# A change to a kernel

A Trainium2 kernel in raw Bass. Each change is traced through the code before it is run; then its result is given, and at the end why.

## The inputs

From the reference program:

~~~python
kernel_name = 'mk_seq_postln_d1_jaxref_r4_94e149'
~~~

The reference program's inputs, by name, type and shape:

~~~text
L0_attn_x: float32 [16, 1024, 256]
L0_attn_qW: float32 [4, 64, 64]
L0_attn_qb: float32 [4, 64]
L0_attn_kW: float32 [4, 64, 64]
L0_attn_kb: float32 [4, 64]
L0_attn_vW: float32 [4, 64, 64]
L0_attn_vb: float32 [4, 64]
L0_attn_oW: float32 [4, 64, 64]
L0_attn_ob: float32 [4, 64]
L0_attn_J: float32 [256]
L0_ffn_router_w: float32 [16, 256]
L0_ffn_correction_bias: float32 [16]
L0_ffn_gate_w: float32 [16, 256, 64]
L0_ffn_up_w: float32 [16, 256, 64]
L0_ffn_down_w: float32 [16, 64, 256]
L0_ffn_shared_gate_w: float32 [512, 256]
L0_ffn_shared_up_w: float32 [512, 256]
L0_ffn_shared_down_w: float32 [256, 512]
~~~

## The kernel

This version passes the check below. Parts that the changes do not touch are left out, as marked.

~~~python
from contextlib import ExitStack
import concourse.bass as bass
import numpy as np
from concourse import mybir
ALU = mybir.AluOpType
ACT = mybir.ActivationFunctionType
F32 = mybir.dt.float32
F16 = mybir.dt.float16
BF16 = mybir.dt.bfloat16
AX = mybir.AxisListType.X
P = 128
B, T, D = 16, 1024, 256
# ... lines 13 to 17 left out
NTOK = B * T
TB = 512
NTB = NTOK // TB
SUB = TB // P
E, EH, HS = 16, 64, 512
CR, CS = E * EH // P, HS // P
CH = CR + CS
# ... lines 25 to 29 left out
    def step(ins):
        ins.then_inc(S.sem, 1)
# ... lines 32 to 42 left out
        step(V.scalar_tensor_tensor(out=x, in0=x, scalar=-shrink, in1=u, op0=ALU.mult, op1=ALU.mult))
# ... lines 44 to 46 left out
    step(V.scalar_tensor_tensor(out=x, in0=x, scalar=10.0 / 3.0, in1=x, op0=ALU.add, op1=ALU.mult))
    S.wait(dve, rnd, "p2")
    step(V.scalar_tensor_tensor(out=y, in0=x, scalar=5.0, in1=y, op0=ALU.add, op1=ALU.mult))
class Steps:
    def __init__(self, sem, names):
        self.sem, self.at, self.n = sem, {s: i + 1 for i, s in enumerate(names)}, len(names)
    def wait(self, eng, rnd, step):
        eng.wait_ge(self.sem, rnd * self.n + self.at[step])
def small_math(eng, nc, sem):
    count = [0]
    def link(ins):
        ins.then_inc(sem, 1)
        count[0] += 1
        eng.wait_ge(sem, count[0])
    return link, count
def attention(nc, x, qW, qb, kW, kb, vW, vb, oW, ob, J, x1):
    xrows = x.rearrange("b t d -> (b t) d")
    with ExitStack() as ctx:
        def sb(name, shape, dt=F32):
            return ctx.enter_context(nc.sbuf_tensor(name, shape, dt))
        def sem(name):
            return ctx.enter_context(nc.semaphore(name))
# ... lines 69 to 90 left out
        half = sb("half", [P, 2, 2])
# ... lines 92 to 94 left out
        id32 = sb("id32", [P, P])
# ... lines 96 to 102 left out
        base = prob[:, 0:3, :].rearrange("p a b -> p (a b)")
# ... lines 104 to 110 left out
        psS = ctx.enter_context(nc.psum_tensor("psS", [P, 2, T], F32))
        psO = ctx.enter_context(nc.psum_tensor("psO", [P, 2, 512], F32))
        pr = ctx.enter_context(nc.psum_tensor("pr", [P, 2, 512], F32))
# ... lines 114 to 138 left out
        DV_QKV = Steps(sem("dve_qkv"), ["qk", "sq", "n2a", "n2", *RSQRT, "norm", "qhi", "khi", "qlo", "klo", "qdup", "kdup"])
        DV_V = Steps(sem("dve_v"), ["v"])
        DV_LN = Steps(sem("dve_ln"), [f"stats{s}" for s in range(ST)] + [f"mean{s}" for s in range(ST)] + [*RSQRT]
                      + [f"out{s}" for s in range(ST)])
        DV_NORM = Steps(sem("dve_norm"), ["o0", "r0", "m0", "o1", "r1", "m1"])
        DV_OT = Steps(sem("dve_ot"), ["n0", "n1"])
        NW = 6 + 4
        block = ctx.enter_context(nc.Block())
        def each_iteration(eng, prologue, body, tail, batch_end=lambda b, par: None):
# ... lines 148 to 168 left out
        PIECES = {0: "qk a", 1: "qk a", 3: "out 0", 4: "out 0", 6: "qk b", 7: "qk b", 9: "out 1", 10: "out 1", 12: "v", 13: "v"}
        PART = {0: 0, 1: 1, 3: 0, 4: 1, 6: 0, 7: 1, 9: 0, 10: 1, 12: 0, 13: 1}
        @block.sync
        def _(sp):
            sp.dma_start(jrow, J.partition_broadcast(P)).then_inc(j_loaded, 16)
            def load_x(w):
                if not (isinstance(w, int) and w == 0):
                    PL_X.wait(sp, w - 1, "lo")
                sp.dma_start(xt[:], xrows[bass.ds(w * 2 * P, 2 * P), :].rearrange("(k p) d -> p k d", p=P)).then_inc(x_loaded, 16)
            def turn_x(w, k):
                PL_X.wait(sp, w, "lo")
                sp.sem_inc(sp_passed, 1)
                if not (isinstance(w, int) and w < 2):
                    PE_V.wait(sp, w - 2, "v")
                    sp.sem_inc(sp_passed, 1)
                sp.dma_start_transpose(xT[:, k].rearrange("p t k c b -> p (t k c) b"),
                                       x16[:].rearrange("p t k c e r -> p (t k c e r)")).then_inc(x_turned, 16)
            def turn_qk(u, k, par, s):
                DV_QKV.wait(sp, u, "kdup")
                sp.sem_inc(sp_passed, 1)
                sp.dma_start_transpose(qk[:, par, :, :, s * P:s * P + P].rearrange("p m a t -> p (m a) t"),
                                       parts[:, k].rearrange("p m h s d -> p (m h s d)")).then_inc(turned[k], 16)
            def prologue():
                load_x(0)
                for m, v in enumerate((qb, kb, vb, ob)):
                    sp.dma_start(bbase[:, m], v.partition_broadcast(P)).then_inc(w_loaded, 16)
                for j in range(4):
                    for second in range(2):
                        r = 32 * j + DH * second
                        sp.dma_start(wobase[r:r + DH], oW[:, DH * j:DH * j + DH].rearrange("w d o -> d w o")).then_inc(wo_loaded, 16)
                for w in range(5):
                    turn_x(w, w % 2)
                    load_x(w + 1)
                    for u in (2 * w - 2, 2 * w - 1):
                        if u >= 0:
                            turn_qk(u, u % 2, 0, u)
            def body(g, hg, b, par, edge):
# ... lines 206 to 209 left out
                if hg == 0:
                    if edge != "first":
                        sp.wait_ge(x1_stored, b * 16)
                    sp.dma_start(ysb[:, par], token_tiles(xrows, b)).then_inc(y_loaded, 16)
# ... lines 214 to 218 left out
            def store(b, par):
                DV_LN.wait(sp, b, f"out{ST - 1}")
                sp.dma_start(token_tiles(x1, b), ysb[:, par]).then_inc(x1_stored, 16)
            def batch_end(b, par):
                if isinstance(b, int) and b == 0:
                    sp.sem_inc(x1_stored, 16)
                else:
                    store(b - 1, 1 - par)
            def tail():
                store(B - 1, 1)
                sp.wait_ge(x1_stored, 16 * (B + 1))
            each_iteration(sp, prologue, body, tail, batch_end)
        @block.gpsimd
        def _(pool):
            link, count = small_math(pool, nc, pool_setup)
            link(nc.gpsimd.memset(id32[:], 0.0))
            link(nc.gpsimd.affine_select(out=id32[:], in_=id32[:], compare_op=ALU.not_equal, fill=1.0, base=0,
                                         pattern=[[-1, P]], channel_multiplier=1))
            def split_x(w, k):
# ... lines 238 to 250 left out
                G.tensor_tensor(lo, twice, hi, ALU.subtract).then_inc(PL_X.sem, 1)
# ... lines 252 to 256 left out
            link(nc.gpsimd.affine_select(out=rows4[:], in_=rows4[:], compare_op=ALU.is_ge, fill=0.0, base=0,
                                         pattern=[[-32, 4]], channel_multiplier=1))
            link(nc.gpsimd.affine_select(out=rows4[:], in_=rows4[:], compare_op=ALU.is_ge, fill=0.0, base=DH - 1,
                                         pattern=[[32, 4]], channel_multiplier=-1))
# ... lines 261 to 267 left out
            for i in range(4):
                for o in range(4):
# ... lines 270 to 277 left out
                    else:
                        nc.gpsimd.tensor_tensor(bo[:, cols], bo[:, cols], src, ALU.subtract if minus else ALU.add).then_inc(pool_setup, 1)
# ... lines 280 to 306 left out
        def _(act):
            for m, w in enumerate((qW, kW, vW)):
                for half in range(2):
                    act.dma_start(wbase[64 * half:64 * half + 64, m], w.rearrange("w d o -> d w o")).then_inc(w_loaded, 16)
# ... lines 311 to 330 left out
        def _(dve):
# ... lines 332 to 341 left out
            def step(S, ins):
                ins.then_inc(S.sem, 1)
# ... lines 344 to 364 left out
            for i in range(4):
                for o in range(4):
# ... lines 367 to 372 left out
                    else:
                        V.tensor_tensor(bqkv[:, :, cols], bqkv[:, :, cols], src, ALU.add if sgn > 0 else ALU.subtract).then_inc(dve_setup, 1)
# ... lines 375 to 392 left out
            dve.sem_inc(proj_added, 1)
# ... lines 394 to 477 left out
            def prologue():
                for u in range(ST):
                    k, w = u % 2, u // 2
                    if k == 0:
                        scale_of_x(w + 1, (w + 1) % 2)
                        unscale_of_x(w + 1, (w + 1) % 2)
                    take_qk(u, k, w % 2, psS[:, k].rearrange("p (m c) -> p m c", m=2))
                    squares(u)
                    inverse_norms(u)
                    if k:
                        for tile in range(2):
                            take_v(w, tile, w % 2, 0, 2 * w + tile, None)
                    normalise(u, k, 16 * (u // 2) if u > 1 else None)
                    low_parts(u, k)
# ... lines 492 to 535 left out
            def tail():
                turn, divide = norm(4 * B - 1, True)
                for h in range(2):
                    turn(h)
                    divide(h)
                for i in range(NOG):
                    add_proj(2 * B - 1, 1, i)
                ln_stats(B - 1, 1)
                ln_mean(B - 1)
                ln_rstd(B - 1)
                ln_out(B - 1, 1)
            each_iteration(dve, prologue, body, tail)
        @block.tensor
        def _(pe):
            def project(slot, tiles, buf, banks, done, part=None):
                for c in range(4) if part is None else (2 * part, 2 * part + 1):
                    for xp, wp in ((0, 0), (1, 0), (0, 1)):
                        for e in range(2):
                            r = slice(64 * e, 64 * e + 64)
                            mm = pe.matmul(banks[:, e, 0:D], xT[r, buf, xp, tiles[e], c, :], wqkv[r, wp, c, slot, :],
                                           start=(c == 0 and xp == wp), stop=(c == 3 and wp == 1), tile_position=(64 * e, 0),
                                           skip_group_check=True)
                if part != 0:
                    mm.then_inc(done, 1)
            def out_proj(n, hp, i, part):
# ... lines 561 to 564 left out
                for e in range(2):
                    t, r = e ^ part, slice(64 * e, 64 * e + 64)
                    mm = pe.matmul(pr[:, t, 0:D], ot[r, P * (t0 + t):P * (t0 + t) + P], wo[r, hp, :], start=(part == 0),
                                   stop=(part == 1), tile_position=(64 * e, 0), skip_group_check=True)
                mm.then_inc(proj_done if part else proj_half, 1)
            def added(pr, i):
                pe.wait_ge(proj_added, pr * NOG + i + 2)
            def scores(g, hg, par, s, j, first):
# ... lines 573 to 576 left out
                for e in range(2):
                    r = slice(64 * e, 64 * e + 64)
                    mm = pe.matmul(psS[:, n % 2, 512 * e:512 * e + 512], qk[r, par, 1, pair, P * s:P * s + P],
                                   qk[r, par, 0, pair, 512 * h:512 * h + 512], start=True, stop=True, tile_position=(64 * e, 0))
                mm.then_inc(scores_done, 1)
            def pv(g, s, h):
# ... lines 583 to 587 left out
                for j in range(4):
                    mm = pe.matmul(psO[32 * j:32 * j + 32, h, :], vstat[:, s, j].rearrange("p a d -> p (a d)"),
                                   prob[:, (4 * s + 2 * h + j // 2) % 8, 512 * (j % 2):512 * (j % 2) + 512], start=(s == 0), stop=(s == ST - 1),
                                   tile_position=(0, 32 * j))
                mm.then_inc(pv_done, 1)
            def prologue():
                pe.wait_ge(dve_setup, DVE_SETUP)
                for w in range(ST // 2):
                    pe.wait_ge(x_turned, 16 * (w + 1))
                    for k in range(2):
                        if w:
                            DV_QKV.wait(pe, 2 * w - 2 + k, "qk")
                        project(0, (k, k), w % 2, psS[:, k].rearrange("p (m c) -> p m c", m=2), PE_QK.sem)
                    if w:
                        DV_V.wait(pe, 2 * w - 1, "v")
                    project(1, (0, 1), w % 2, pr[:], PE_V.sem)
                for k in range(2):
                    DV_QKV.wait(pe, ST - 2 + k, "qk")
                pe.wait_ge(pool_setup, POOL_SETUP)
            def filler(g, hg, b, edge, slot):
# ... lines 608 to 613 left out
                piece, part = PIECES[slot], PART.get(slot)
                opens = part != 1
                if prep and piece == "qk a":
# ... lines 617 to 619 left out
                    project(0, (0, 0), hg % 2, pr[:], PE_QK.sem, part)
                if prep and piece == "qk b":
# ... lines 622 to 625 left out
                    project(0, (1, 1), hg % 2, pr[:], PE_QK.sem, part)
                if prep and piece == "v":
# ... lines 628 to 631 left out
                    project(1, (0, 1), hg % 2, pr[:], PE_V.sem, part)
# ... lines 633 to 641 left out
            def body(g, hg, b, par, edge):
                first = hg == 0 and edge == "first"
# ... lines 644 to 658 left out
            def tail():
                g = 4 * B - 1
                pv(g, ST - 1, 1)
                for i in range(NOG):
                    added(2 * B - 1, i - 1)
                    for part in range(2):
                        out_proj(2 * B - 1, 1, i, part)
# ... lines 666 to 670 left out
def feed_forward(nc, x1, rw, cb, gw, uw, dw, sgw, suw, sdw, out):
    with ExitStack() as ctx:
        def sb(name, shape, dt=F32):
            return ctx.enter_context(nc.sbuf_tensor(name, shape, dt))
        def ps(name, shape):
            return ctx.enter_context(nc.psum_tensor(name, shape, F32))
        def sem(name):
            return ctx.enter_context(nc.semaphore(name))
        wf = sb("w_f32", [P, 3, CH * D])
        wg, wu = (wf[:, m].rearrange("p (a c h) -> p a c h", a=2, c=CH) for m in (0, 1))
        wd = wf[:, 2].rearrange("p (c o) -> p c o", c=CH)
# ... lines 682 to 687 left out
        unscale = sb("unscale", [P, 3])
        wr = sb("w_router", [P, 2, E])
        sgl = sb("sg_load", [P, CS, D])
        sul = sb("su_load", [P, CS, D])
        sdl = sb("sd_load", [P, 2, HS])
# ... lines 693 to 704 stand in the diff
        xT16 = sb("xT16", [P, 2, 2, 2, TB], F16)
        sc = sb("sc", [P, SUB, E])
        sbias = sb("sbias", [P, SUB, E])
        masked = sb("masked", [P, SUB, E])
        w = sb("w", [P, SUB, E])
# ... lines 710 to 712 left out
        gsum = sb("gsum", [P, SUB, 4])
        gmask = sb("gmask", [P, SUB, 4])
        gpen = sb("gpen", [P, SUB, 4])
        cg = sb("cg", [P, 2, SUB, 4, 4])
# ... lines 717 to 723 stand in the diff
        rstd = sb("rstdb", [P, SUB])
        ru = sb("rub", [P, SUB])
# ... lines 726 to 732 stand in the diff
        pool_setup, pe_setup, dve_setup = sem("fpool_setup"), sem("fpe_setup"), sem("fdve_setup")
        x_loaded = [sem(f"fx_loaded{k}") for k in range(2)]
        stored = sem("stored")
        wmax_all = sem("wmax_all")
        PE_F = Steps(sem("pe_front"), ["x0", "x1", "logits", "comb"])
        AC_F = Steps(sem("act_front"), ["x0", "h0", "x1", "h1", "sigmoid"])
        DV_X = Steps(sem("fdve_x"), ["l0", "l1"])
# ... lines 740 to 752 stand in the diff
        NS = 7
        block = ctx.enter_context(nc.Block())
        def tiles(eng, prologue, main, tail):
            prologue()
            main(0, 0, "first")
            with eng.Fori(0, (NTB - 2) // 2) as h:
                for odd in range(2):
                    main(h * 2 + 1 + odd, 1 - odd, "")
            main(NTB - 1, 1, "last")
            tail()
        def rows(a, i):
            return a[bass.ds(i * TB, TB), :].rearrange("(s p) d -> p s d", p=P)
# ... lines 765 to 771 stand in the diff
                sp.dma_start(xb[:, k], rows(x1, i)).then_inc(x_loaded[k], 16)
            def prologue():
                load(0, 0)
# ... lines 775 to 784 stand in the diff
            def main(i, k, edge):
                if edge != "last":
                    if edge != "first":
                        DV_L.wait(sp, i - 1, "y")
# ... lines 789 to 794 stand in the diff
            tiles(sp, prologue, main, tail)
        @block.gpsimd
        def _(pool):
            link, c = small_math(pool, nc, pool_setup)
# ... lines 799 to 814 stand in the diff
        @block.scalar
        def _(act):
            def front(i, k, what):
                if what < 2:
                    PE_F.wait(act, i, f"x{what}")
                    step(AC_F, nc.scalar.mul(xT[:, k, what, :], psF[:], XS))
                    step(AC_F, nc.scalar.mul(xT16[:, k, 0, what, :], psF[:], XS))
                else:
                    PE_F.wait(act, i, "logits")
                    step(AC_F, nc.scalar.activation(sc[:].rearrange("p s e -> p (s e)"), psF[:, 0:SUB * E], ACT.Sigmoid,
                                                    scale=1.0 / XS))
            def high(i, c, edge):
                if not (edge == "first" and c < 4):
                    act.wait_ge(down_done, i * CH + c - 3)
                DV_C.wait(act, i, last_of(c))
                nc.scalar.copy(hid16[:, c % 4, 0, :], hid[:, c % 2, :]).then_inc(high_done, 1)
            def prologue():
# ... lines 832 to 838 stand in the diff
                act.wait_ge(dve_setup, SCALES)
                for m in range(3):
                    nc.scalar.activation(wh[:, m, 0], wf[:, m], ACT.Identity, scale=wscale[:, m:m + 1]).then_inc(high_setup, 1)
            def main(i, k, edge):
                for c in range(CH):
                    PE_C.wait(act, i, f"gate{c}")
                    if c >= 2:
# ... lines 846 to 852 stand in the diff
                    elif edge != "first":
                        high(i - 1, CH - 1, "")
                    if edge != "last" and c in (4, 5, 7):
                        front(i + 1, 1 - k, (4, 5, 7).index(c))
            tiles(act, prologue, main, lambda: high(NTB - 1, CH - 1, ""))
        @block.vector
# ... lines 859 to 865 stand in the diff
                if n == 0:
                    V.tensor_copy(wr[:], psC[:, 0:2 * E].rearrange("p (a e) -> p a e", a=2)).then_inc(dve_setup, 1)
            def find_maxima(*matrices):
                dve.wait_ge(dve_setup, NS)
                for m in matrices:
                    dve.wait_ge(loads[m], 16 * NLOADS[m])
                    V.tensor_reduce(wmax[:, m:m + 1], wf[:, m], AX, ALU.max, apply_absolute_value=True).then_inc(dve_setup, 1)
            def scale_weights():
                done = MAXIMA
                def link(ins):
                    nonlocal done
                    ins.then_inc(dve_setup, 1)
                    done += 1
                    dve.wait_ge(dve_setup, done)
# ... lines 880 to 890 left out
                for m in range(3):
                    dve.wait_ge(high_setup, m + 1)
                    V.scalar_tensor_tensor(out=wh[:, m, 1], in0=wf[:, m], scalar=wscale[:, m:m + 1], in1=wh[:, m, 0],
                                           op0=ALU.mult, op1=ALU.subtract).then_inc(dve_setup, 1)
# ... lines 895 to 898 left out
            def low(i, c):
                dve.wait_ge(high_done, i * CH + c + 1)
                V.tensor_tensor(hid16[:, c % 4, 1, :], hid[:, c % 2, :], hid16[:, c % 4, 0, :], ALU.subtract).then_inc(low_done, 1)
            def tt(i, name, out_, a, b, op, after=None):
                if after:
                    DV_F.wait(dve, i, after)
                step(DV_F, V.tensor_tensor(out_, a, b, op))
            def router_steps(i, k):
# ... lines 907 to 922 left out
                def s1():
# ... lines 924 to 928 left out
                    DV_F.wait(dve, i, "gall")
                    step(DV_F, V.tensor_reduce(gpen[:], cg[:, 0], AX, ALU.add))
                    DV_F.wait(dve, i, "grank")
                    step(DV_F, V.tensor_scalar(gmask[:], gpen[:], 2.0, None, ALU.is_lt))
                    DV_F.wait(dve, i, "gmask")
# ... lines 934 to 936 left out
                def s2():
                    DV_F.wait(dve, i, "masked")
# ... lines 939 to 941 left out
                    DV_F.wait(dve, i, f"best{SUB - 1}")
                    step(DV_F, V.memset(best[:, :, 4:8], TAKEN))
                def s3():
                    DV_F.wait(dve, i, "spent")
# ... lines 946 to 948 left out
                def s4():
                    DV_F.wait(dve, i, f"taken{SUB - 1}")
                    step(DV_F, V.tensor_scalar(sel[:], sel[:], TAKEN, None, ALU.is_equal))
                    tt(i, "w", w[:], sc[:], sel[:], ALU.mult, "esel")
                    DV_F.wait(dve, i, "w")
                    step(DV_F, V.tensor_reduce(wsum[:], w[:], AX, ALU.add))
                    DV_F.wait(dve, i, "ws")
                    step(DV_F, V.tensor_scalar(wsum[:], wsum[:], 1e-20, None, ALU.add))
                def s5():
                    DV_F.wait(dve, i, "wr")
# ... lines 959 to 981 stand in the diff
                    low(i - 1, CH - 1)
# ... lines 983 to 995 stand in the diff
                step(DV_L, V.scalar_tensor_tensor(out=y[:].rearrange("p s d -> p (s d)"), in0=psD[:].rearrange("p a b -> p (a b)"),
                                                  scalar=unscale[:, 2:3], in1=xb[:, k].rearrange("p s d -> p (s d)"),
                                                  op0=ALU.mult, op1=ALU.add))
            def norm_stats(i):
# ... lines 1000 to 1006 left out
            def norm_out(i):
                rsqrt(dve, V, DV_L, i, f"a{SUB - 1}", rstd[:], mv[:, :, 1], ru[:], 1e-5, 1.0)
                DV_L.wait(dve, i, RSQRT[-1])
                for s in range(SUB):
                    step(DV_L, V.tensor_scalar(y[:, s, :], y[:, s, :], mv[:, s, 0:1], rstd[:, s:s + 1],
                                               ALU.subtract, ALU.mult))
            def prologue():
                low_x(0, 0)
                find_maxima(0)
                for s in router_steps(0, 0):
                    s()
                combine(0, 0)
# ... lines 1019 to 1028 stand in the diff
                        if c == 2:
                            norm_stats(i - 1)
                        if c == 3:
                            norm_out(i - 1)
                    if edge != "last":
                        if c == 6:
                            low_x(i + 1, 1 - k)
                        if c == 7:
                            steps[0]()
                            steps[1]()
                        if c == 8:
                            steps[2]()
                        if c == 9:
                            steps[3]()
                            steps[4]()
                            steps[5]()
                        if c == 10:
                            combine(i + 1, 1 - k)
                if edge != "last":
                    copy_comb(i + 1, 1 - k)
            def tail():
                low(NTB - 1, CH - 1)
# ... lines 1051 to 1057 stand in the diff
            pe.wait_ge(shared_loaded, 16 * 5)
            for a in range(2):
                mm = pe.transpose(psC[:, E * a:E * a + E], rl[0:E, P * a:P * a + P], id32[0:E, 0:E])
            mm.then_inc(pe_setup, 1)
            for src, dst in ((sgl, psG), (sul, psU)):
                for a in range(2):
                    for s in range(CS):
                        mm = pe.transpose(dst[:, a, P * s:P * s + P], src[:, s, P * a:P * a + P], id32[:])
                    mm.then_inc(pe_setup, 1)
            for r in range(2):
                for s in range(CS):
                    mm = pe.transpose(psD[:, r, P * s:P * s + P], sdl[:, r, P * s:P * s + P], id32[:])
                mm.then_inc(pe_setup, 1)
# ... lines 1071 to 1076 stand in the diff
                    mm = pe.transpose(psF[:, P * s:P * s + P], xb[:, k, s, P * a:P * a + P], id32[:])
                step(PE_F, mm)
            def front_logits(i, k):
                AC_F.wait(pe, i, "h1")
                for s in range(SUB):
                    for a in range(2):
# ... lines 1083 to 1091 stand in the diff
                    if name == "gate":
                        if c >= 2:
                            DV_C.wait(pe, i, f"u{c - 2}")
                        elif edge != "first":
                            DV_C.wait(pe, i - 1, f"u{CH - 2 + c}")
                    for a in range(2):
                        for wp, xp in ((0, 0), (0, 1), (1, 0)):
# ... lines 1099 to 1112 stand in the diff
                    pe.wait_ge(dve_setup, SCALES + 3)
                elif c == 0:
                    DV_L.wait(pe, i - 1, "y")
                for s in range(SUB):
                    for hp, wp in ((0, 0), (0, 1), (1, 0)):
                        mm = pe.matmul(psD[:, s // 2, D * (s % 2):D * (s % 2) + D], hid16[:, c % 4, hp, P * s:P * s + P],
                                       wd16[:, wp, c, :], start=(c == 0 and s % 2 == 0 and hp == wp),
                                       stop=(c == CH - 1 and hp == 1), skip_group_check=True)
                mm.then_inc(down_done, 1)
            def prologue():
                pe.wait_ge(dve_setup, NS)
                front_x(0, 0, 0, 0)
                front_x(0, 0, 1, 0)
                front_logits(0, 0)
                front_comb(0, 0)
                pe.wait_ge(dve_setup, SCALES + 2)
            def main(i, k, edge, load):
                for c in range(CH):
                    if c == 0:
                        DV_X.wait(pe, i, "l1")
                    gate_up(i, k, c, edge)
                    if c >= 2:
                        down(i, c - 2, edge == "first")
                    elif edge != "first":
                        down(i - 1, CH - 2 + c, False)
                    if edge != "last":
                        if c in (3, 4):
                            front_x(i + 1, 1 - k, c - 3, load)
                        if c == 6:
                            front_logits(i + 1, 1 - k)
                        if c == 11:
                            front_comb(i + 1, 1 - k)
            prologue()
            main(0, 0, "first", 0)
            with pe.Fori(0, (NTB - 2) // 2) as h:
                for odd in range(2):
                    main(h * 2 + 1 + odd, 1 - odd, "", h + 1)
# ... lines 1150 to 1156 stand in the diff
        "L0_attn_ob", "L0_attn_J", "L0_ffn_router_w", "L0_ffn_correction_bias", "L0_ffn_gate_w", "L0_ffn_up_w",
        "L0_ffn_down_w", "L0_ffn_shared_gate_w", "L0_ffn_shared_up_w", "L0_ffn_shared_down_w"]
def program(nc, ins, out):
    x, qW, qb, kW, kb, vW, vb, oW, ob, J, rw, cb, gw, uw, dw, sgw, suw, sdw = ins
    x1 = nc.dram_tensor("x1", (NTOK, D), F32, kind="Internal").ap()
    attention(nc, x, qW, qb, kW, kb, vW, vb, oW, ob, J, x1)
    feed_forward(nc, x1, rw, cb, gw, uw, dw, sgw, suw, sdw, out.rearrange("b t d -> (b t) d"))
def kernel(**inputs):
# ... lines 1165 to 1168 left out
    for name in _INS:
        a = np.ascontiguousarray(inputs[name])
        arrays[f"in_{name}"] = a
        ins.append(nc.dram_tensor(f"in_{name}", a.shape, mybir.dt.from_np(a.dtype), kind="ExternalInput").ap())
# ... lines 1173 to 1175 left out
~~~

## The check

Each version is built for the chip and then run in the instruction-level simulator with its race detector on. The run must end, and the outputs must be finite and agree with the reference within bounds. A version can fail by a data race, a semaphore race, a deadlock, NaN or inf, wrong values, a read of memory that it has not written, or a refusal by the build. The simulator fills memory that was never written with NaN and refuses most reads of bytes that still belong to an earlier tile. The race detector takes semaphore waits and drains, with what follows from them, as order. Queue order serves between TensorE's matmuls and transposes, except in the row-tile case below; on another engine it does not order a compute instruction's write after an earlier compute instruction's read, whatever the distance. It also counts as data races, when nothing orders them, two engines on one PSUM bank and 32-partition quadrant, reads included; two matmuls from different row tiles of one tiling mode into one bank and quadrant; and two Pool instructions in which different Q7 cores both read or both write the same 16 partitions, the cores being counted from each operand's start partition. A wait on an engine's compute instruction covers its earlier compute instructions. Most reads of SBUF or PSUM bytes last written under another tensor's name are refused, padding included.

## Change 1, to the kernel above

~~~diff
--- before.py
+++ after.py
@@ -693,12 +693,11 @@
         rl = sb("r_load", [P, D])
         cbias = sb("c_bias", [P, E])
         id32 = sb("id32b", [P, P])
-        idb = sb("idb", [P, P], BF16)
         lower = sb("lower", [P, 4, 4])
-        pick = sb("pick", [P, CR, P], BF16)
+        spread = sb("spread", [P, 2, CR, TB])
         xb = sb("xb", [P, 2, SUB, D])
         xT = sb("xTb", [P, 2, 2, TB])
-        cT = sb("cT", [P, 2, TB], BF16)
+        cT = sb("cT", [E, TB])
         sig = sb("sig", [P, 2, TB])
         hid = sb("hid", [P, 2, TB])
         hid16 = sb("hid16", [P, 4, 2, TB], F16)
@@ -717,7 +716,7 @@
         best = sb("best", [P, SUB, 8])
         sel = sb("sel", [P, SUB, E])
         wsum = sb("wsum", [P, SUB])
-        comb = sb("comb", [P, SUB, P], BF16)
+        comb_rows = nc.dram_tensor("comb_rows", [2, E, TB], F32, kind="Internal")
         y = sb("yb", [P, SUB, D])
         st6 = sb("st6b", [P, SUB, 6])
         mv = sb("mvb", [P, SUB, 2])
@@ -726,7 +725,6 @@
         spare = sb("spareb", [P, 1])
         psG, psU, psD = ps("psG", [P, 2, TB]), ps("psU", [P, 2, TB]), ps("psD", [P, 2, TB])
         psC, psF = ps("psC", [P, TB]), ps("psF", [P, TB])
-        psFh = psF[:].bitcast(BF16)
         loads = [sem(n) for n in ("gate_loaded", "up_loaded", "down_loaded")]
         shared_loaded = sem("shared_loaded")
         high_setup = sem("high_setup")
@@ -740,13 +738,15 @@
         RSTEPS = ["sb", "mx", "mn", "top1", "t2a", "t2b", "top2", "gsum", "ggt", "geq", "gtie", "gall", "grank",
                   "gmask", "gpen", "m1", "masked", *[f"best{s}" for s in range(SUB)], "spent",
                   *[f"taken{s}" for s in range(SUB)], "esel", "w", "ws", "wr", "rec",
-                  "comb", "c1", "r1", "c2", "r2", "c3", "cT"]
+                  "comb", "cT"]
         DV_F = Steps(sem("dve_front"), RSTEPS)
-        PE_C = Steps(sem("pe_chunk"), [f"{n}{c}" for c in range(CH) for n in ("gate", "up", "comb")[:3 if c < CR else 2]])
+        comb_stored, comb_spread = sem("comb_stored"), [[sem(f"comb_spread{k}{h}") for h in range(2)] for k in range(2)]
+        spread_passed = sem("spread_passed")
+        PE_C = Steps(sem("pe_chunk"), [f"{n}{c}" for c in range(CH) for n in ("gate", "up")])
         down_done = sem("down_done")
         sig_done = sem("sig_done")
         high_done, low_done = sem("high_done"), sem("low_done")
-        DV_C = Steps(sem("dve_chunk"), [f"{n}{c}" for c in range(CH) for n in ("g", "u", "h")[:3 if c < CR else 2]])
+        DV_C = Steps(sem("dve_chunk"), [f"{n}{c}" for c in range(CH) for n in ("u", "h")[:1 if c < CS else 2]])
         DV_L = Steps(sem("dve_lnb"), ["y"] + [f"s{i}" for i in range(SUB)] + [f"a{i}" for i in range(SUB)] + [*RSQRT]
                      + [f"n{i}" for i in range(SUB)])
         NLOADS = (2, 2, 1)
@@ -765,7 +765,7 @@
         def step(S, ins):
             ins.then_inc(S.sem, 1)
         def last_of(c):
-            return f"h{c}" if c < CR else f"u{c}"
+            return f"u{c}" if c < CS else f"h{c}"
         @block.sync
         def _(sp):
             def load(i, k):
@@ -775,10 +775,26 @@
                 sp.dma_start(rl[0:E], rw).then_inc(shared_loaded, 16)
                 sp.dma_start(cbias[:], cb.partition_broadcast(P)).then_inc(shared_loaded, 16)
                 for half in range(2):
-                    sp.dma_start(wg[:, half, 0:CR, :].rearrange("p c (e h) -> p (c e) h", e=2),
+                    sp.dma_start(wg[:, half, CS:CH, :].rearrange("p c (e h) -> p (c e) h", e=2),
                                  gw[:, P * half:P * half + P, :].rearrange("e c h -> c e h")).then_inc(loads[0], 16)
-                sp.dma_start(wd[:, 0:CR, :], dw.rearrange("(c e) h o -> (e h) c o", e=2)).then_inc(loads[2], 16)
+                sp.dma_start(wd[:, CS:CH, :], dw.rearrange("(c e) h o -> (e h) c o", e=2)).then_inc(loads[2], 16)
                 sp.sem_inc(stored, 16)
+                spread_comb(0, 0, "first")
+            def spread_comb(i, k, edge):
+                DV_F.wait(sp, i, "cT")
+                sp.sem_inc(spread_passed, 1)
+                sp.dma_start(comb_rows[k], cT[:]).then_inc(comb_stored, 16)
+                sp.wait_ge(comb_stored, 16 * i + 16)
+                sp.sem_inc(spread_passed, 1)
+                if edge == "":
+                    DV_C.wait(sp, i - 2, f"h{CH - 1}")
+                    sp.sem_inc(spread_passed, 1)
+                for early in range(2):
+                    cs = slice(CR // 2 * early, CR // 2 * early + CR // 2)
+                    for e in range(2):
+                        rows_of = comb_rows[k].rearrange("(c e) t -> e c t", e=2)[e][cs]
+                        sp.dma_start(spread[EH * e:EH * e + EH, k, cs],
+                                     rows_of.unsqueeze(0).to_broadcast([EH, CR // 2, TB])).then_inc(comb_spread[k][early], 16)
             def store(i):
                 DV_L.wait(sp, i, f"n{SUB - 1}")
                 sp.dma_start(rows(out, i), y[:]).then_inc(stored, 16)
@@ -789,6 +805,8 @@
                     load(i + 1, 1 - k)
                 if edge != "first":
                     store(i - 1)
+                if edge != "last":
+                    spread_comb(i + 1, 1 - k, edge)
             def tail():
                 store(NTB - 1)
                 sp.wait_ge(stored, 16 * (NTB + 1))
@@ -799,16 +817,9 @@
             link(nc.gpsimd.memset(id32[:], 0.0))
             link(nc.gpsimd.affine_select(out=id32[:], in_=id32[:], compare_op=ALU.not_equal, fill=1.0, base=0,
                                          pattern=[[-1, P]], channel_multiplier=1))
-            link(nc.gpsimd.tensor_copy(idb[:], id32[:]))
             link(nc.gpsimd.memset(lower[:], 1.0))
             link(nc.gpsimd.affine_select(out=lower[:], in_=lower[:], compare_op=ALU.is_gt, fill=0.0, base=0,
                                          pattern=[[1, 4], [-1, 4]], channel_multiplier=0))
-            link(nc.gpsimd.memset(pick[:], 0.0))
-            for part in range(3):
-                v = pick[:].rearrange("p c (e h) -> p c e h", e=2)
-                link(nc.gpsimd.affine_select(out=v, in_=v, compare_op=ALU.not_equal, fill=1.0, base=-E * part,
-                                             pattern=[[-2, CR], [-1, 2], [0, EH]], channel_multiplier=1))
-            link(nc.gpsimd.memset(comb[:], 0.0))
             assert c[0] == FPOOL_SETUP
             pool.wait_ge(dve_setup, MAXIMA)
             nc.gpsimd.partition_all_reduce(wall[:], wmax[:], P, bass.bass_isa.ReduceOp.max).then_inc(wmax_all, 1)
@@ -832,7 +843,7 @@
                 for src, dst in ((sgw, sgl), (suw, sul), (sdw, sdl)):
                     act.dma_start(dst[:], src.rearrange("(s p) d -> p s d", p=P)).then_inc(shared_loaded, 16)
                 for half in range(2):
-                    act.dma_start(wu[:, half, 0:CR, :].rearrange("p c (e h) -> p (c e) h", e=2),
+                    act.dma_start(wu[:, half, CS:CH, :].rearrange("p c (e h) -> p (c e) h", e=2),
                                   uw[:, P * half:P * half + P, :].rearrange("e c h -> c e h")).then_inc(loads[1], 16)
                 for what in range(3):
                     front(0, 0, what)
@@ -846,7 +857,7 @@
                         DV_C.wait(act, i, f"u{c - 2}")
                     elif edge != "first":
                         DV_C.wait(act, i - 1, f"u{CH - 2 + c}")
-                    nc.scalar.activation(sig[:, c % 2, :], psG[:, c % 2, :], ACT.Sigmoid,
+                    nc.scalar.activation(sig[:, c % 2, :], psG[:, c % 2, :], ACT.Silu,
                                          scale=unscale[:, 0:1]).then_inc(sig_done, 1)
                     if c:
                         high(i, c - 1, edge)
@@ -859,7 +870,7 @@
         def _(dve):
             V = nc.vector
             banks = [psG[:, 0], psG[:, 1], psU[:, 0], psU[:, 1], psD[:, 0], psD[:, 1]]
-            dsts = [wg[:, 0, CR:], wg[:, 1, CR:], wu[:, 0, CR:], wu[:, 1, CR:], wd[:, CR:, 0:P], wd[:, CR:, P:2 * P]]
+            dsts = [wg[:, 0, 0:CS], wg[:, 1, 0:CS], wu[:, 0, 0:CS], wu[:, 1, 0:CS], wd[:, 0:CS, 0:P], wd[:, 0:CS, P:2 * P]]
             for n, (bank, dst) in enumerate(zip(banks, dsts)):
                 dve.wait_ge(pe_setup, n + 2)
                 V.tensor_copy(dst, bank.rearrange("p (s t) -> p s t", t=P)).then_inc(dve_setup, 1)
@@ -959,23 +970,13 @@
                     step(DV_F, V.reciprocal(wsum[:], wsum[:]))
                 return s0, s1, s2, s3, s4, s5
             def combine(i, k):
-                c1, c2, c3 = (comb[:, :, E * n:E * n + E] for n in range(3))
                 tt(i, "comb", w[:], w[:], wsum[:].unsqueeze(2).to_broadcast([P, SUB, E]), ALU.mult, "rec")
-                DV_F.wait(dve, i, "comb")
-                step(DV_F, V.tensor_copy(c1, w[:]))
-                tt(i, "r1", w[:], w[:], c1, ALU.subtract, "c1")
-                DV_F.wait(dve, i, "r1")
-                step(DV_F, V.tensor_copy(c2, w[:]))
-                tt(i, "r2", w[:], w[:], c2, ALU.subtract, "c2")
-                DV_F.wait(dve, i, "r2")
-                step(DV_F, V.tensor_copy(c3, w[:]))
             def copy_comb(i, k):
                 PE_F.wait(dve, i, "comb")
-                step(DV_F, V.tensor_copy(cT[:, k, :], psFh[:, 0:TB]))
-            def chunk(i, k, c, edge):
-                dve.wait_ge(sig_done, i * CH + c + 1)
-                step(DV_C, V.scalar_tensor_tensor(out=sig[:, c % 2], in0=psG[:, c % 2], scalar=unscale[:, 0:1],
-                                                  in1=sig[:, c % 2], op0=ALU.mult, op1=ALU.mult))
+                if not (isinstance(i, int) and i == 0):
+                    dve.wait_ge(comb_stored, 16 * i)
+                step(DV_F, V.tensor_copy(cT[:], psF[0:E, 0:TB]))
+            def chunk(i, k, c, edge, h):
                 if c:
                     low(i, c - 1)
                 elif edge != "first":
@@ -983,13 +984,14 @@
                 PE_C.wait(dve, i, f"up{c}")
                 if c >= 2 or edge != "first":
                     dve.wait_ge(low_done, i * CH + c - 1)
-                DV_C.wait(dve, i, f"g{c}")
+                dve.wait_ge(sig_done, i * CH + c + 1)
                 step(DV_C, V.scalar_tensor_tensor(out=hid[:, c % 2], in0=psU[:, c % 2], scalar=unscale[:, 1:2],
                                                   in1=sig[:, c % 2], op0=ALU.mult, op1=ALU.mult))
-                if c < CR:
-                    PE_C.wait(dve, i, f"comb{c}")
+                if c >= CS:
+                    if c in (CS, CS + CR // 2):
+                        dve.wait_ge(comb_spread[k][c > CS], h * 32 + 32)
                     DV_C.wait(dve, i, f"u{c}")
-                    step(DV_C, V.tensor_tensor(hid[:, c % 2], hid[:, c % 2], psC[:], ALU.mult))
+                    step(DV_C, V.tensor_tensor(hid[:, c % 2], hid[:, c % 2], spread[:, k, c - CS], ALU.mult))
             def residual(i, k):
                 dve.wait_ge(down_done, i * CH + CH)
                 dve.wait_ge(stored, i * 16 + 16)
@@ -1019,10 +1021,10 @@
                 find_maxima(2, 1)
                 copy_comb(0, 0)
                 scale_weights()
-            def main(i, k, edge):
+            def main(i, k, edge, h):
                 steps = router_steps(i + 1, 1 - k)
                 for c in range(CH):
-                    chunk(i, k, c, edge)
+                    chunk(i, k, c, edge, h)
                     if edge != "first":
                         if c == 1:
                             residual(i - 1, 1 - k)
@@ -1051,7 +1053,13 @@
                 residual(NTB - 1, 1)
                 norm_stats(NTB - 1)
                 norm_out(NTB - 1)
-            tiles(dve, prologue, main, tail)
+            prologue()
+            main(0, 0, "first", 0)
+            with dve.Fori(0, (NTB - 2) // 2) as h:
+                for odd in range(2):
+                    main(h * 2 + 1 + odd, 1 - odd, "", h + odd)
+            main(NTB - 1, 1, "last", NTB // 2 - 1)
+            tail()
         @block.tensor
         def _(pe):
             pe.wait_ge(pool_setup, FPOOL_SETUP)
@@ -1071,6 +1079,8 @@
             def front_x(i, k, a, load):
                 if a == 0:
                     pe.wait_ge(x_loaded[k], load * 16 + 16)
+                    if not (isinstance(i, int) and i == 0):
+                        DV_F.wait(pe, i - 1, "cT")
                 else:
                     AC_F.wait(pe, i, "h0")
                 for s in range(SUB):
@@ -1083,9 +1093,9 @@
                         mm = pe.matmul(psF[:, E * s:E * s + E], xT[:, k, a, P * s:P * s + P], wr[:, a, :], start=(a == 0), stop=(a == 1))
                 step(PE_F, mm)
             def front_comb(i, k):
-                DV_F.wait(pe, i, "c3")
+                DV_F.wait(pe, i, "comb")
                 for s in range(SUB):
-                    mm = pe.transpose(psFh[:, P * s:P * s + P], comb[:, s, :], idb[:])
+                    mm = pe.transpose(psF[0:E, P * s:P * s + P], w[:, s, :], id32[:])
                 step(PE_F, mm)
             def gate_up(i, k, c, edge):
                 for w_, ps_, name in ((wg16, psG, "gate"), (wu16, psU, "up")):
@@ -1099,14 +1109,6 @@
                             mm = pe.matmul(ps_[:, c % 2, :], w_[:, wp, a, c, :], xT16[:, k, xp, a, :],
                                            start=(a == 0 and wp == xp), stop=(a == 1 and wp == 1))
                     step(PE_C, mm)
-                if c == 0:
-                    DV_F.wait(pe, i, "cT")
-                if c < CR:
-                    if c:
-                        DV_C.wait(pe, i, f"h{c - 1}")
-                    elif edge != "first":
-                        DV_C.wait(pe, i - 1, f"h{CR - 1}")
-                    step(PE_C, pe.matmul(psC[:], pick[:, c, :], cT[:, k, :], start=True, stop=True))
             def down(i, c, first_tile):
                 pe.wait_ge(low_done, i * CH + c + 1)
                 if c == 0 and first_tile:
@@ -1150,7 +1152,7 @@
             main(NTB - 1, 1, "last", None)
             for c in (CH - 2, CH - 1):
                 down(NTB - 1, c, False)
-FPOOL_SETUP = 10
+FPOOL_SETUP = 4
 MAXIMA = 7 + 3
 SCALES = MAXIMA + 8
 _INS = ["L0_attn_x", "L0_attn_qW", "L0_attn_qb", "L0_attn_kW", "L0_attn_kb", "L0_attn_vW", "L0_attn_vb", "L0_attn_oW",
~~~

### Trace

1. Hunks in order.
 - Tensors: `idb`, `pick`, `comb` go. `spread` [P, 2, 8, 512] F32 comes, `cT` becomes [16, 512] F32, and `comb_rows` is a DRAM tensor [2, 16, 512]. The `psFh` view goes.
 - Steps: `RSTEPS` ends "comb", "cT". `PE_C` has gate and up only. `DV_C` has u for c<4, then u and h. New semaphores are `comb_stored`, four `comb_spread`, and `spread_passed`. `last_of` is inverted.
 - SP: routed weights load into chunks 4..11; `spread_comb` is new.
 - Pool: six setup links go.
 - ACT: `wu` loads into chunks 4..11; Sigmoid becomes Silu.
 - DVE: shared weights go to chunks 0..3, `combine` is short, `copy_comb` and `chunk` are changed, and an index h is passed to `main`.
 - PE: `front_x` gains a wait, `front_comb` transposes fp32 `w`, and the pick matmul with its waits goes. `FPOOL_SETUP` = 4.

2. Space. CR = 16*64/128 = 8, CS = 4, CH = 12. `spread` costs 2*8*512*4 = 32 KiB per partition. The large tensors are wf 36 KiB, the six fp16 halves of it 36, shared loads 12, `spread` 32, xb 8, xT 8, xT16 8, hid16 8, sig 4, hid 4, y 4 and cT 2. That is 162 KiB plus a few KiB of small ones, well below the roughly 208 KiB usable on this chip by the Trainium skill's SBUF page. There is room.

3. Chunk renumbering. `wg[:, half, CS:CH, :]` takes expert 2c+e at chunk 4+c, as do `wu` and `wd`. The six `dsts` all use `0:CS`, so all 12 chunks of each matrix are filled before `find_maxima`. Gate, up and down share one order, and a sum over chunks does not care about it beyond rounding.

4. Step counts. DVE issues u0, u1, u2, u3, u4, h4, ..., u11, h11, which is 20 steps in the order of `DV_C`. PE issues gate and up per c, 24 in all, matching `PE_C`. DV_F ends with `tt(i, "comb", ...)` and then the cT copy. Pool has memset and affine_select for `id32`, and the same pair for `lower`: 4 links, so the assert holds. PE waits for 4, and DVE reaches `lower` only after `pe_setup`.

5. Silu and `sig`. `sig` now holds silu(g*unscale), equal to the removed product of sigmoid and scaled gate. The DVE u step waits `dve.wait_ge(sig_done, i * CH + c + 1)` and is the only reader of `sig`. ACT rewrites a slot after `DV_C.wait(act, i, f"u{c - 2}")`. Does the loss of the g step leave psG unordered? PE writes `psG[:, c % 2]` after u(c-2), and u(c-2) waited for sig_done of c-2, so ACT's read is done. Silu is in the function list of the Trainium skill's ScalarE page. Both banks' waits close.

6. `hid`. u(c) writes `hid[:, c % 2]` after `low_done >= i*12 + c - 1`, which means low(c-2) is finished, and low(c-2) waited for high(c-2). `high` waits `last_of(c)`: u3 for c=3, h4 for c=4, h11 for c=11. All these names exist, and each is the final writer.

7. `front_comb`. `pe.transpose(psF[0:E, P * s:P * s + P], w[:, s, :], id32[:])`: a [128, 16] fp32 input, a [128, 128] identity, a [16, 128] output, four blocks filling one 2 KiB bank. Nothing accumulates, and only partitions 0..15 are read back. Are the source bytes stable? PE waits DV_F "comb", the last write of `w`. DVE writes `w` again only in a later router, after `copy_comb` waited PE_F "comb". Between `combine(i + 1)` at c=10 and `copy_comb` stands only chunk 11, which does not touch `w`.

8. psF reuse. The removed `DV_F.wait(pe, i, "cT")` at c=0 kept `front_x(i+1)` from overwriting psF before the copy. The new `DV_F.wait(pe, i - 1, "cT")` inside `front_x`, called with i+1, waits for tile i. For i=1 that is tile 0, and the skipped case is only tile 0. ACT's sigmoid read of psF precedes front_comb through the router, whose opening lines are left out but whose later "comb" step is as much behind them as "c3" was. ACT's rewrite of `sc` for i+1 follows logits(i+1), thus cT(i), thus the "w" read. Other order that the old wait gave also survives through this one.

9. `cT`. DVE writes cT(i) after `comb_stored >= 16*i`, so stores 0..i-1 have finished reading it. Tile 1 waits 16, tile 31 waits 496. The store of tile i is issued after cT(i), so no later increment can meet that wait early. By the Trainium skill's DMA page the full count of 16 means the data has landed. SP waits 16*i+16 before reading `comb_rows`, which is the required DRAM read-after-write wait.

10. Reuse of `comb_rows[k]`. Store i+2 overwrites what spread DMAs i read. SP waits cT(i+2), issued by DVE at the end of main(i+1). Main(i) on DVE waited both halves of `comb_spread[k]` at c=4 and c=8. The read is therefore complete.

11. Spread layout. `rearrange("(c e) t -> e c t", e=2)[e][cs]` gives [4, 512] with expert 2c+e, broadcast over 64 partitions at 64*e. Partition 64e+h of `spread[:, k, c]` matches the hidden row `(e h)` of chunk 4+c. Both DMA sides have shape [64, 4, 512], and repetition is on the source, which the DMA page permits. Every element of `spread` for k is written before it is read.

12. `comb_spread` counts. Two DMAs give 32 per use. DVE waits `h * 32 + 32`: tile 0 waits 32; loop h=0 odd=0 is tile 1, k=1, 32; odd=1 is tile 2, k=0, index 1, 64; the last loop trip h=14 gives tile 30, index 15, 512; tile 31 has index 15, 512. Occurrence numbers agree. Could the next use's increments satisfy an earlier wait? For edge "" SP waits `DV_C.wait(sp, i - 2, "h11")`, behind DVE's earlier waits. Tiles 0 and 1 are first uses and need none. The same wait orders the overwrite after the h reads. `spread_passed` is never waited on.

13. SP blocking. SP prologue waits cT(0) after all its weight loads; ACT issues the other loads, so DVE can reach cT(0). SP main(0) then loads tile 1, which PE needs at c=3. In main(i), SP does load(i+1) after y(i-1) (DVE c=1), store(i-1) after n3 (DVE c=3), then waits cT(i+1) at the end of DVE main(i). Does DVE main(i) need anything behind that? Its spread(i) was issued in SP main(i-1), and `residual(i-1)` needs store(i-2), also from main(i-1). Front_comb at PE c=11 waits "comb" from DVE c=10, and DVE chunk 11 needs only PE's up11 and chunk 9 and 10 work, issued before it. No cycle.

14. Operands. The h step reads `hid` and `spread`, both from partition 0. DVE reads psF alone from PSUM in the copy, fp32 to SBUF. psC after setup has no user left, so dropping its waits exposes nothing.

15. Weighing. No fault was found. The riskiest new access is the spread DMA over a slot that DVE read two tiles earlier, with the round trip through `comb_rows`; `DV_C.wait(sp, i - 2, f"h{CH - 1}")` and `sp.wait_ge(comb_stored, 16 * i + 16)` close it. What remains is the unseen simulator treatment of Silu. The forecast is a pass.

Verdict before the run: it passes the check (chance of passing: 86 in 100).

### Result

The version passed the check. It also gave the right result on a Trainium2 chip.

## Why change 1 passed

A near version failed with a semaphore race:

~~~text
SemaphoreRace: DVE (I-17456) increments semaphore 152:dve_chunk from 3 to 4 and is not ordered after PE (I-18791)'s wait for it >= 3, which can be met by DVE (I-17454) (incremented it to 3) and also by this update: on hardware the wait may pass after either.
~~~

From that version to this one (the hunks that bear on the fault; 14 others are left out):

~~~diff
--- before.py
+++ after.py
@@ -741,11 +739,13 @@
                   "gmask", "gpen", "m1", "masked", *[f"best{s}" for s in range(SUB)], "spent",
                   *[f"taken{s}" for s in range(SUB)], "esel", "w", "ws", "wr", "rec",
-                  "comb", "c1", "r1", "c2", "r2", "c3", "cT"]
+                  "comb", "cT"]
         DV_F = Steps(sem("dve_front"), RSTEPS)
-        PE_C = Steps(sem("pe_chunk"), [f"{n}{c}" for c in range(CH) for n in ("gate", "up", "comb")[:3 if c < CR else 2]])
+        comb_stored, comb_spread = sem("comb_stored"), [[sem(f"comb_spread{k}{h}") for h in range(2)] for k in range(2)]
+        spread_passed = sem("spread_passed")
+        PE_C = Steps(sem("pe_chunk"), [f"{n}{c}" for c in range(CH) for n in ("gate", "up")])
         down_done = sem("down_done")
         sig_done = sem("sig_done")
         high_done, low_done = sem("high_done"), sem("low_done")
-        DV_C = Steps(sem("dve_chunk"), [f"{n}{c}" for c in range(CH) for n in ("g", "u", "h")[:3 if c < CR else 2]])
+        DV_C = Steps(sem("dve_chunk"), [f"{n}{c}" for c in range(CH) for n in ("u", "h")[:1 if c < CS else 2]])
         DV_L = Steps(sem("dve_lnb"), ["y"] + [f"s{i}" for i in range(SUB)] + [f"a{i}" for i in range(SUB)] + [*RSQRT]
                      + [f"n{i}" for i in range(SUB)])
@@ -960,20 +971,11 @@
                 return s0, s1, s2, s3, s4, s5
             def combine(i, k):
-                c1, c2, c3 = (comb[:, :, E * n:E * n + E] for n in range(3))
                 tt(i, "comb", w[:], w[:], wsum[:].unsqueeze(2).to_broadcast([P, SUB, E]), ALU.mult, "rec")
-                DV_F.wait(dve, i, "comb")
-                step(DV_F, V.tensor_copy(c1, w[:]))
-                tt(i, "r1", w[:], w[:], c1, ALU.subtract, "c1")
-                DV_F.wait(dve, i, "r1")
-                step(DV_F, V.tensor_copy(c2, w[:]))
-                tt(i, "r2", w[:], w[:], c2, ALU.subtract, "c2")
-                DV_F.wait(dve, i, "r2")
-                step(DV_F, V.tensor_copy(c3, w[:]))
             def copy_comb(i, k):
                 PE_F.wait(dve, i, "comb")
-                step(DV_F, V.tensor_copy(cT[:, k, :], psFh[:, 0:TB]))
-            def chunk(i, k, c, edge):
-                dve.wait_ge(sig_done, i * CH + c + 1)
-                dve.sem_inc(DV_C.sem, 1)
+                if not (isinstance(i, int) and i == 0):
+                    dve.wait_ge(comb_stored, 16 * i)
+                step(DV_F, V.tensor_copy(cT[:], psF[0:E, 0:TB]))
+            def chunk(i, k, c, edge, h):
                 if c:
                     low(i, c - 1)
@@ -983,11 +985,12 @@
                 if c >= 2 or edge != "first":
                     dve.wait_ge(low_done, i * CH + c - 1)
-                DV_C.wait(dve, i, f"g{c}")
+                dve.wait_ge(sig_done, i * CH + c + 1)
                 step(DV_C, V.scalar_tensor_tensor(out=hid[:, c % 2], in0=psU[:, c % 2], scalar=unscale[:, 1:2],
                                                   in1=sig[:, c % 2], op0=ALU.mult, op1=ALU.mult))
-                if c < CR:
-                    PE_C.wait(dve, i, f"comb{c}")
+                if c >= CS:
+                    if c in (CS, CS + CR // 2):
+                        dve.wait_ge(comb_spread[k][c > CS], h * 32 + 32)
                     DV_C.wait(dve, i, f"u{c}")
-                    step(DV_C, V.tensor_tensor(hid[:, c % 2], hid[:, c % 2], psC[:], ALU.mult))
+                    step(DV_C, V.tensor_tensor(hid[:, c % 2], hid[:, c % 2], spread[:, k, c - CS], ALU.mult))
             def residual(i, k):
                 dve.wait_ge(down_done, i * CH + CH)
@@ -1099,12 +1110,4 @@
                                            start=(a == 0 and wp == xp), stop=(a == 1 and wp == 1))
                     step(PE_C, mm)
-                if c == 0:
-                    DV_F.wait(pe, i, "cT")
-                if c < CR:
-                    if c:
-                        DV_C.wait(pe, i, f"h{c - 1}")
-                    elif edge != "first":
-                        DV_C.wait(pe, i - 1, f"h{CR - 1}")
-                    step(PE_C, pe.matmul(psC[:], pick[:, c, :], cT[:, k, :], start=True, stop=True))
             def down(i, c, first_tile):
                 pe.wait_ge(low_done, i * CH + c + 1)
~~~

The easy place to break is the `DV_C` count once ACT computes Silu and DVE's g step has no work left. The near version kept the slot with a bare `dve.sem_inc(DV_C.sem, 1)`.

There the names run g0, u0, h0, so PE's removed `DV_C.wait(pe, i, f"h{c - 1}")` for chunk 1 of tile 0 is the wait for 3. The message has I-17454 reach 3, likely the h0 multiply, and I-17456 go from 3 to 4, likely chunk 1's `sem_inc`.

The Trainium skill's PSUM page states the rule: a sequencer instruction waits only for dispatch of earlier engine work, not for its completion. The bare increment may therefore land while h0 still runs. The count then reads 3, and PE could overwrite psC under the multiply. That chip outcome was not run.

Here `DV_C` names only u and h, each counted by `step(DV_C, ...)` on a DVE compute instruction. ACT is awaited through `dve.wait_ge(sig_done, i * CH + c + 1)`, which adds nothing to `DV_C`. PE's h waits leave with the psC matmul. The new `sem_inc` calls in `spread_comb` feed `spread_passed`, on which no printed line waits.

The trace in hindsight. The forecast was right. Step 4 decided it: it counts 20 `DV_C` steps, 4 + 2*8, all issued as DVE u and h instructions, and step 5 covers the loss of g. Neither names the danger of keeping the slot with a sequencer increment; step 15 puts the spread round trip first instead.

Step 13 is false where it says chunk 11 "needs only PE's up11 and chunk 9 and 10 work": it also waits `sig_done` for i*12+12, ACT's activation of chunk 11 itself. That activation follows gate11 and u9, so no cycle appears.

Step 8 rested partly on left-out router lines. The pass settles step 15's doubt about Silu in the simulator, and the reported chip run gave the right result too.

To carry over. When a compute step drops out of a counted semaphore sequence, check that its name is removed and the counts renumbered, rather than kept by a bare sequencer increment that is ordered neither after the wait nor after the increments the wait counts, since it can land before the engine instruction ahead of it completes.
